# Reordering of score issue, the shared projection bank's schedule and the row lay-out DMAs in a fused adaLN attention block

A Trainium2 kernel in raw Bass, reviewed for correctness before it was run.

## The reference

~~~python
import numpy as np
import jax
import jax.numpy as jnp
def _softmax(x, axis=-1):
    return jax.nn.softmax(x, axis=axis)
def _gelu(x):
    return jax.nn.gelu(x, approximate=True)
def _silu(x):
    return jax.nn.silu(x)
def _sigmoid(x):
    return jax.nn.sigmoid(x)
def _layernorm(x, axis=-1, eps=1e-05):
    m = jnp.mean(x, axis=axis, keepdims=True)
    v = jnp.var(x, axis=axis, keepdims=True)
    return (x - m) / jnp.sqrt(v + eps)
def _scatter_add(tgt, idx, src, axis=0):
    return tgt.at[idx].add(src)
def _segment_sum(src, seg, n):
    return jax.ops.segment_sum(src, seg, n)
kernel_name = 'mk_adaln_d1_jaxref_r8_e801e7'
def setup_inputs(seed: int=0):
    np.random.seed(seed)
    _w = jnp.asarray
    def _L0_attn_setup():
        import jax, jax.numpy as jnp
        import numpy as np
        from math import sqrt
        EMBED = 128
        HEADS = 16
        key = jax.random.key(seed)
        k1, k2, k3, k4, k5 = jax.random.split(key, 5)
        x = jax.random.normal(k1, (2, 256, EMBED), dtype=jnp.float32)
        s = 1.0 / sqrt(EMBED)
        W_qkv = jax.random.normal(k2, (EMBED, 3 * EMBED), dtype=jnp.float32) * s
        b_qkv = jax.random.normal(k3, (3 * EMBED,), dtype=jnp.float32) * 0.01
        W_out = jax.random.normal(k4, (EMBED, EMBED), dtype=jnp.float32) * s
        b_out = jax.random.normal(k5, (EMBED,), dtype=jnp.float32) * 0.01
        return {'x': x, 'W_qkv': W_qkv, 'b_qkv': b_qkv, 'W_out': W_out, 'b_out': b_out}
    _L0_attn_in = _L0_attn_setup()
    def _L0_ffn_setup():
        import jax, jax.numpy as jnp
        import numpy as np
        BLOCK_SIZE = 32
        FP6_E2M3_MAX = 7.5
        def _build_fp6_e2m3_grid():
            vals = set()
            for bits in range(64):
                s = bits >> 5 & 1
                e = bits >> 3 & 3
                m = bits & 7
                v = m / 8.0 if e == 0 else (1.0 + m / 8.0) * 2.0 ** (e - 1)
                vals.add(-v if s else v)
            return np.array(sorted(vals), dtype=np.float32)
        _GRID = jnp.asarray(_build_fp6_e2m3_grid())
        def _nearest_on_grid(x, grid):
            idx = jnp.clip(jnp.searchsorted(grid, x), 0, grid.shape[0] - 1)
            idx_lo = jnp.maximum(idx - 1, 0)
            v_hi = grid[idx]
            v_lo = grid[idx_lo]
            return jnp.where(jnp.abs(x - v_lo) <= jnp.abs(x - v_hi), v_lo, v_hi)
        def _mx_quantize(t, eps=1e-30):
            rows, K = t.shape
            blocks = t.reshape(rows, K // BLOCK_SIZE, BLOCK_SIZE)
            scales = jnp.maximum(jnp.max(jnp.abs(blocks), axis=-1) / FP6_E2M3_MAX, eps)
            q = _nearest_on_grid(blocks / scales[..., None], _GRID)
            return (q, scales)
        key = jax.random.key(seed)
        k1, k2, k3 = jax.random.split(key, 3)
        x = jax.random.normal(k1, (8, 1024, 128), dtype=jnp.float32)
        weight = jax.random.normal(k2, (128, 128), dtype=jnp.float32) * 0.02
        bias = jax.random.normal(k3, (128,), dtype=jnp.float32) * 0.02
        return {'x': x, 'weight': weight, 'bias': bias}
    _L0_ffn_in = _L0_ffn_setup()
    _L0_c = _w((lambda *s: np.random.randn(*s).astype(np.float32) * 0.05)(16, 128))
    _L0_wmod = _w((lambda *s: np.random.randn(*s).astype(np.float32) * 0.05)(128, 6 * 128) * 128 ** (-0.5))
    _d = {'L0_attn_x': _L0_attn_in['x'], 'L0_attn_W_qkv': _L0_attn_in['W_qkv'], 'L0_attn_b_qkv': _L0_attn_in['b_qkv'], 'L0_attn_W_out': _L0_attn_in['W_out'], 'L0_attn_b_out': _L0_attn_in['b_out'], 'L0_ffn_weight': _L0_ffn_in['weight'], 'L0_ffn_bias': _L0_ffn_in['bias'], 'L0_c': _L0_c, 'L0_wmod': _L0_wmod}
    _x0 = _d['L0_attn_x']
    _d['L0_attn_x'] = jax.random.normal(jax.random.fold_in(jax.random.key(seed), 1), (16, 256, 128), dtype=_x0.dtype)
    del _x0
    return _d
def reference(L0_attn_x, L0_attn_W_qkv, L0_attn_b_qkv, L0_attn_W_out, L0_attn_b_out, L0_ffn_weight, L0_ffn_bias, L0_c, L0_wmod):
    def _L0_attn_ref(x, W_qkv, b_qkv, W_out, b_out):
        import jax, jax.numpy as jnp
        import numpy as np
        from math import sqrt
        EMBED = 128
        HEADS = 16
        B, N, E = x.shape
        H = HEADS
        d = E // H
        qkv = x @ W_qkv + b_qkv
        q, k, v = jnp.split(qkv, 3, axis=2)
        q = q.reshape(B, N, H, d)
        k = k.reshape(B, N, H, d)
        v = v.reshape(B, N, H, d)
        energy = jnp.einsum('bqhe,bkhe->bqhk', q, k)
        attn = jax.nn.softmax(energy, axis=-1) / sqrt(E)
        out = jnp.einsum('bihv,bvhd->bihd', attn, v)
        out = out.reshape(B, N, E)
        return out @ W_out + b_out
    def _L0_ffn_ref(x, weight, bias):
        import jax, jax.numpy as jnp
        import numpy as np
        BLOCK_SIZE = 32
        FP6_E2M3_MAX = 7.5
        def _build_fp6_e2m3_grid():
            vals = set()
            for bits in range(64):
                s = bits >> 5 & 1
                e = bits >> 3 & 3
                m = bits & 7
                v = m / 8.0 if e == 0 else (1.0 + m / 8.0) * 2.0 ** (e - 1)
                vals.add(-v if s else v)
            return np.array(sorted(vals), dtype=np.float32)
        _GRID = jnp.asarray(_build_fp6_e2m3_grid())
        def _nearest_on_grid(x, grid):
            idx = jnp.clip(jnp.searchsorted(grid, x), 0, grid.shape[0] - 1)
            idx_lo = jnp.maximum(idx - 1, 0)
            v_hi = grid[idx]
            v_lo = grid[idx_lo]
            return jnp.where(jnp.abs(x - v_lo) <= jnp.abs(x - v_hi), v_lo, v_hi)
        def _mx_quantize(t, eps=1e-30):
            rows, K = t.shape
            blocks = t.reshape(rows, K // BLOCK_SIZE, BLOCK_SIZE)
            scales = jnp.maximum(jnp.max(jnp.abs(blocks), axis=-1) / FP6_E2M3_MAX, eps)
            q = _nearest_on_grid(blocks / scales[..., None], _GRID)
            return (q, scales)
        batch_shape = x.shape[:-1]
        in_features = x.shape[-1]
        x2 = x.astype(jnp.float32).reshape(-1, in_features)
        w2 = weight.astype(jnp.float32)
        xq, xs = _mx_quantize(x2)
        wq, ws = _mx_quantize(w2)
        xd = (xq * xs[..., None]).reshape(x2.shape)
        wd = (wq * ws[..., None]).reshape(w2.shape)
        out = xd @ wd.T + bias
        return out.reshape(*batch_shape, -1)
    x = L0_attn_x
    mod = (_silu(L0_c) @ L0_wmod).reshape(L0_c.shape[0], 6, 1, -1)
    sa, ca, ga, sb, cb, gb = (mod[:, 0], mod[:, 1], mod[:, 2], mod[:, 3], mod[:, 4], mod[:, 5])
    ga = (2 * (ga >= 0) - 1) * jnp.maximum(jnp.abs(ga), 0.25)
    gb = (2 * (gb >= 0) - 1) * jnp.maximum(jnp.abs(gb), 0.25)
    h = _layernorm(x, axis=-1) * (1 + ca) + sa
    x = x + ga * _L0_attn_ref(h, L0_attn_W_qkv, L0_attn_b_qkv, L0_attn_W_out, L0_attn_b_out)
    h = _layernorm(x, axis=-1) * (1 + cb) + sb
    x = x + gb * _L0_ffn_ref(h, L0_ffn_weight, L0_ffn_bias)
    return x
_drawn_inputs = setup_inputs
def setup_inputs(seed=0):
    import zlib
    import numpy as np
    out = dict(_drawn_inputs(seed))
    spreads = {}
    factors = {'L0_attn_W_qkv': 5.749,
     'L0_attn_b_qkv': 8.0,
     'L0_attn_W_out': 5.742,
     'L0_attn_b_out': 27.312,
     'L0_ffn_bias': 8.0}
    for name, (base, spread) in spreads.items():
        noise = np.random.default_rng([zlib.crc32(name.encode()), seed]).standard_normal(out[name].shape)
        drawn = base * np.exp(spread * noise) if base else spread * noise
        out[name] = jnp.asarray(drawn.astype(out[name].dtype))
    for name, factor in factors.items():
        out[name] = (out[name] * factor).astype(out[name].dtype)
    return out
~~~

## The kernel before

This version passed the check below.

Parts that the change does not touch are left out, as marked.

~~~python
from contextlib import ExitStack
import concourse.bass as bass
from concourse import mybir
F32 = mybir.dt.float32
F32R = mybir.dt.float32r
FP8 = mybir.dt.float8e4
ALU = mybir.AluOpType
ACT = mybir.ActivationFunctionType
AX_X = mybir.AxisListType.X
P = 128
NB = 16
T = 256
QT = T // P
E = 128
H = 16
D = E // H
NPAIR = NB // 2
TP = 2 * T
BLK = 32
NBLK = QT * E // BLK
FP6_MAX = 7.5
SUB = 64.0
SCALE_FLOOR = 1e-30
LN_EPS = 1e-5
HALF = H // 2
QUAD = 4 * D
ROWS1 = 62
ROWS2 = 64
LEAD = 20
RING = 3
MODB_RING = 4
P1_BANKS = 3
HEAD = [8 * (u // 8) + 2 * (u % 4) + (u % 8) // 4 for u in range(16)]
def adaln_block(nc, x, w_qkv, b_qkv, w_out, b_out, w_ffn, b_ffn, cond, w_mod, out):
    mod_rows_dram = nc.dram_tensor("mod_rows_dram", [NB, 4 * E], F32, kind="Internal").ap()
    parts_dram = nc.dram_tensor("parts_dram", [NPAIR, 2, P, 4, TP], F32, kind="Internal").ap()
    with ExitStack() as ctx:
        def sb(name, shape, dt=F32):
            return ctx.enter_context(nc.sbuf_tensor(name, shape, dt))
        def ps(name, shape):
            return ctx.enter_context(nc.psum_tensor(name, shape, F32))
        def sem(name):
            return ctx.enter_context(nc.semaphore(name))
# ... lines 44 to 155 left out
        xT_full = sem("xT_full")
        hT_saved = sem("hT_saved")
        q_full = sem("q_full")
        q_saved = sem("q_saved")
        k_full = sem("k_full")
        k_saved = sem("k_saved")
        low_ready = sem("low_ready")
        parts_stored = [sem("q_parts_stored"), sem("k_parts_stored")]
        laid_out = [sem(f"laid_out{i}") for i in range(RING)]
        v_full = sem("v_full")
        v_saved = sem("v_saved")
        p1_full = sem("p1_full")
        max_done = sem("max_done")
        max_high = sem("max_high")
        max_split = sem("max_split")
        maxT_full = sem("maxT_full")
        maxT_saved = sem("maxT_saved")
        max_placed = [sem("max_placed0"), sem("max_placed1")]
        p2_full = sem("p2_full")
# ... lines 175 to 210 left out
        def pre_pair(b):
            if b == -3 or b == -2:
                return b + 3
            return (b + 3) // 2 if b % 2 and 1 <= b <= 2 * NPAIR - 5 else None
        def low_pair(b):
            return (b + 3) // 2 if b % 2 and -1 <= b <= 2 * NPAIR - 5 else None
        def norm_pair(b):
            return (b + 4) // 2 if b % 2 == 0 and -4 <= b <= 2 * NPAIR - 6 else None
        def has(b):
            return 0 <= b < NB
        def at1(b, s):
            return divmod(16 * b + s + LEAD, 16)
        def has1(b, s):
            return has(at1(b, s)[0])
        STEPS = range(-4, NB + 2)
        x_tok = x.rearrange("b (p t) e -> p b t e", t=QT)
# ... lines 227 to 245 left out
        def quantise(eng, b):
# ... lines 247 to 251 left out
            eng.tensor_tensor(blocks(hd), blocks(hq), sc64[:, :].unsqueeze(2).to_broadcast([P, NBLK, BLK]),
                              ALU.mult).then_inc(hd_ready, 1)
        def low_part(eng, p, kind, saved):
            wait(eng, (saved, 2 * p + 2))
            eng.tensor_tensor(qk_parts[:, p % 2, kind, 1, :], qk_full_sb[:, kind, :],
                              qk_parts[:, p % 2, kind, 0, :].bitcast(F32), ALU.subtract).then_inc(low_ready, 1)
        def lay_out(eng, p, kind, r):
            wait(eng, (parts_stored[kind], 16 * (1 + kind) * (p + 1)), (p2_full, 16 * 2 * (p - RING + 1)))
            if p < RING:
                eng.wait_ge(rows_filled[p], 2)
            rows = q_rows if kind == 0 else k_rows
            by_row = parts_dram[p, kind].rearrange("(i r d) q t -> r (d q) i t", r=2, d=D)
            dst = rows[64 * r:64 * r + QUAD, p % RING, :, :, :].rearrange("a i e t -> a i (e t)")
            eng.dma_start(dst.bitcast(F32), by_row[r]).then_inc(laid_out[p % RING], 16)
        block = ctx.enter_context(nc.Block())
        @block.sync
        def _(sp):
            sp.dma_start(c_sb[:, :], cond).then_inc(c_loaded, 16)
            sp.dma_start(x_all[:, 0:2, :, :], x_tok[:, 0:2]).then_inc(x_in[0], 16)
            sp.dma_start(wmod_sb[:, :], w_mod).then_inc(wmod_loaded, 16)
            sp.dma_start(wqkv_sb[:, :], w_qkv).then_inc(wqkv_loaded, 16)
            for n in range(3):
                sp.dma_start(bqkv_col[:, n:n + 1], b_qkv[n * E:(n + 1) * E].rearrange("(p a) -> p a", a=1)
                             ).then_inc(wqkv_loaded, 16)
            sp.dma_start(x_all[:, 2:4, :, :], x_tok[:, 2:4]).then_inc(x_in[1], 16)
            for dst, src in ((wout_raw[:, :], w_out), (wf_sb[:, :], w_ffn)):
                sp.dma_start(dst, src).then_inc(weights_loaded, 16)
            for dst, src in ((bout_bc, b_out), (bffn_bc, b_ffn)):
                sp.dma_start(dst[:, :], src.rearrange("(a n) -> a n", a=1).to_broadcast([P, E])
                             ).then_inc(weights_loaded, 16)
            sp.dma_start(x_all[:, 4:NB, :, :], x_tok[:, 4:NB]).then_inc(x_in[2], 16)
            def store_parts(p, kind):
                wait(sp, (low_ready, 2 * p + 1 + kind))
                if kind == 0:
                    src = qk_parts[:, p % 2, 0, :, :].bitcast(F32).unsqueeze(1).to_broadcast([P, 2, 2, TP])
                    sp.dma_start(parts_dram[p, 0].rearrange("a (u v) t -> a u v t", v=2), src
                                 ).then_inc(parts_stored[0], 16)
                else:
                    for part in range(2):
                        src = qk_parts[:, p % 2, 1, part:part + 1, :].bitcast(F32).to_broadcast([P, 2, TP])
                        sp.dma_start(parts_dram[p, 1, :, 2 * part:2 * part + 2, :], src
                                     ).then_inc(parts_stored[1], 16)
            def place_max(b, half):
                wait(sp, (maxT_saved, 2 * b + half + 1))
                for r in range(2):
                    sp.dma_start(q_rows[64 * r + ROWS1:64 * r + ROWS2, b // 2 % RING, 4 * half:4 * half + 4,
                                        b % 2, :].bitcast(F32),
                                 maxT[8 * r:8 * r + 8, half, :].bitcast(F32)).then_inc(max_placed[half], 16)
            def load_modb(b):
                was = b - MODB_RING + 1
                wait(sp, (h2_ready, was), (wf_b_ready, was), (bffn_b_ready, was))
                sp.dma_start(modb[:, b % MODB_RING, :, :].rearrange("p a n -> p (a n)"),
                             mod_rows_dram[b:b + 1, :].to_broadcast([P, 4 * E])).then_inc(modb_in[b % MODB_RING], 16)
            def store(b):
                wait(sp, (out_ready, b + 1))
                sp.dma_start(out_tok[:, b:b + 1].rearrange("p a t e -> p (a t) e"), out_sb[:, :, :]
                             ).then_inc(out_stored, 16)
            store_parts(0, 0)
            store_parts(0, 1)
            for kind in range(2):
                for r in range(2):
                    lay_out(sp, 0, kind, r)
            sp.wait_ge(rows_ready, 1)
            sp.dma_start(mod_rows_dram, mod_rows[:, :, :].rearrange("b a n -> b (a n)")).then_inc(rows_stored, 16)
            for b in range(-1, NB + 2):
                p = low_pair(b)
                if b == -1:
                    sp.wait_ge(rows_stored, 16)
                    load_modb(0)
                if has(b + 1) and b >= 0:
                    load_modb(b + 1)
                if has(b - 2):
                    store(b - 2)
                if p is not None:
                    store_parts(p, 0)
                    store_parts(p, 1)
                if has(b + 1):
                    place_max(b + 1, 0)
                if p is not None:
                    lay_out(sp, p, 0, 0)
                    lay_out(sp, p, 1, 0)
                if has(b + 1):
                    place_max(b + 1, 1)
            sp.wait_ge(out_stored, 16 * NB)
        @block.gpsimd
        def _(pool):
            pool.memset(ident[:, :], 0.0).then_inc(ident_zero, 1)
            pool.wait_ge(ident_zero, 1)
            pool.affine_select(out=ident[:, :], in_=ident[:, :], compare_op=ALU.not_equal, fill=1.0, base=0,
                               pattern=[[-1, P]], channel_multiplier=1).then_inc(ident_ready, 1)
            pool.memset(minus_half[:, :], -0.5).then_inc(minus_half_ready, 1)
            pool.wait_ge(ident_ready, 1)
            pool.tensor_copy(ident_r[:, :], ident[:, :]).then_inc(ident_r_ready, 1)
            pool.memset(k_rows[:, 0, :, :, :].bitcast(F32), 1.0).then_inc(rows_filled[0], 1)
            def split_max(b, half):
                wait(pool, (max_done, 16 * b + 8 * half + 8), (maxT_full, 2 * b + half))
                pool.tensor_copy(max_parts[:, :, :, 0, :], neg_max[:, half, :, :, :]).then_inc(max_high, 1)
                wait(pool, (max_high, 2 * b + half + 1))
                pool.tensor_tensor(max_parts[:, :, :, 1, :], neg_max[:, half, :, :, :],
                                   max_parts[:, :, :, 0, :].bitcast(F32), ALU.subtract).then_inc(max_split, 1)
            def normalise1(p, e):
                if e == 0:
                    wait(pool, (stats1_ready, p + 1), (xT_full, p))
                    pool.tensor_tensor(rstd1[:, :], ve1[:, :], minus_half[:, :], ALU.pow).then_inc(rstd1_ready, 1)
                    wait(pool, (rstd1_ready, p + 1))
                for n in range(QT * e, QT * e + QT):
                    ins = pool.tensor_scalar(xhat[:, n, :], x_all[:, 2 * p + n // 2, n % 2, :], nm1[:, n:n + 1],
                                             rstd1[:, n:n + 1], ALU.add, ALU.mult)
                if e == 1:
                    ins.then_inc(xhat_ready, 1)
            def invert_deviation(b):
                wait(pool, (stats2_ready, b + 1))
                pool.tensor_tensor(rstd2[:, :], ve2[:, :], minus_half[:, 0:QT], ALU.pow).then_inc(rstd2_ready, 1)
            def ffn_weights(b):
                wait(pool, (f_full, b), (x1b_ready, b))
                pool.tensor_tensor(wf_b[:, :], wfT[:, :], modb[:, b % MODB_RING, 3, :], ALU.mult
                                   ).then_inc(wf_b_ready, 1)
                pool.tensor_tensor(bffn_b[:, :], bffn_bc[:, :], modb[:, b % MODB_RING, 3, :], ALU.mult
                                   ).then_inc(bffn_b_ready, 1)
            def residual2(b):
                wait(pool, (bffn_b_ready, b + 1), (out_ready, b))
                pool.tensor_tensor(x1b[:, :, :], x1[:, :, :], bffn_b[:, :].unsqueeze(1).to_broadcast([P, QT, E]),
                                   ALU.add).then_inc(x1b_ready, 1)
            def attn_weights(b):
                wait(pool, modb_ready(b), (y_full, b - 1))
                pool.tensor_tensor(wout_b[:, b % 2, :], wout_sc[:, :], modb[:, b % MODB_RING, 0, :], ALU.mult
                                   ).then_inc(wout_b_ready, 1)
                pool.tensor_tensor(bias_b[:, :], attn_bias[:, :], modb[:, b % MODB_RING, 0, :], ALU.mult
                                   ).then_inc(bias_b_ready, 1)
                wait(pool, (bias_b_ready, b + 1), x_ready(b // 2), (x1_ready, b - 1))
                pool.tensor_tensor(x_res[:, b % 2, :, :], x_all[:, b, :, :],
                                   bias_b[:, :].unsqueeze(1).to_broadcast([P, QT, E]), ALU.add
                                   ).then_inc(x_res_ready, 1)
            pool.wait_ge(minus_half_ready, 1)
            for b in STEPS:
                if b == 0:
# ... lines 388 to 390 left out
                if has(b + 1):
                    split_max(b + 1, 0)
                if low_pair(b) is not None:
                    low_part(pool, low_pair(b), 0, q_saved)
                    low_part(pool, low_pair(b), 1, k_saved)
                if has(b):
                    attn_weights(b)
                if norm_pair(b) is not None:
                    normalise1(norm_pair(b), 0)
                if has(b - 1):
# ... lines 401 to 403 left out
                if has(b + 1):
                    split_max(b + 1, 1)
                if norm_pair(b) is not None:
                    normalise1(norm_pair(b), 1)
                if has(b - 1):
# ... lines 409 to 414 left out
        def _(act):
            def fill_q(slot):
                act.activation(q_rows[:, slot, :, :, :], ident[:, 0:1].to_broadcast([P, HALF * TP]).rearrange(
                    "p (i e t) -> p i e t", i=HALF, e=2), ACT.Copy, scale=0.0).then_inc(rows_filled[slot], 1)
            act.wait_ge(c_loaded, 16)
            act.activation(c_exp[:, :], c_sb[:, :], ACT.Exp, scale=-1.0).then_inc(cexp_ready, 1)
            act.wait_ge(ident_ready, 1)
            fill_q(0)
            act.wait_ge(modT_ready, 1)
            act.wait_ge(wqkv_loaded, 16 * 4)
            def save_hT(p):
                for e in range(2):
                    wait(act, (xT_full, p + 1), (v_full, 2 * p - 2))
                    col = slice(2 * p + e, 2 * p + e + 1)
                    act.activation(hT[:, p % 2, e * T:(e + 1) * T], ps_pre[:, e * T:(e + 1) * T], ACT.Identity,
                                   scale=scaleT[:, col], bias=shiftT[:, col]).then_inc(hT_saved, 1)
            def save_qk(p, kind, full, saved, bank=ps_pre):
                wait(act, (full, p + 1), (low_ready, 2 * p), (parts_stored[kind], 16 * (1 + kind) * (p - 1)))
                bias = bqkv_col[:, kind:kind + 1]
                act.activation(qk_full_sb[:, kind, :], bank[:, :], ACT.Identity, bias=bias).then_inc(saved, 1)
                act.activation(qk_parts[:, p % 2, kind, 0, :], bank[:, :], ACT.Identity, bias=bias
                               ).then_inc(saved, 1)
            def save_v(b):
                wait(act, (v_full, b + 1), (pv_done, 4 * (b - 1)))
                act.activation(v_aug[:, b % 2, :, 0:3:2, 0:D],
                               ps_pre[:, 0:T].rearrange("p (n r d) -> p n r d", r=2, d=D), ACT.Copy
                               ).then_inc(v_saved, 1)
            def save_maxT(b, half):
                wait(act, (maxT_full, 2 * b + half + 1), (max_placed[half], 32 * b))
                act.activation(maxT[:, half, :], ps_pre[0:16, 0:T], ACT.Copy).then_inc(maxT_saved, 1)
            def exponentials(b, u):
                v = u // 4
                needs = [(p2_full, 16 * b + u + 1)]
                if u % 4 == 0:
                    needs.append((pv_done, 4 * b + v - 1))
                wait(act, *needs)
                act.activation(probs[:, v % 2, u % 4, :], ps_p2[:, u % 2, :], ACT.Exp).then_inc(exp_done, 1)
            def save(b, full, reader, dst, src, saved, per=1):
                wait(act, (full, per * (b + 1)), (reader, b))
                act.activation(dst, src, ACT.Copy).then_inc(saved, 1)
            for b in STEPS:
                pre = pre_pair(b)
                for s in range(16):
                    if has(b):
                        exponentials(b, s)
                    if s == 1 and pre is not None:
                        save_hT(pre)
                    if s == 1 and has(b - 1):
                        save(b - 1, pv_done, o_full, oT[:, :], ps_o[:, :], oT_saved, 4)
                    if s == 2 and has(b - 2):
                        save(b - 2, hdT_full, f_full, hdT[:, :], ps_post[:, 0:T], hdT_saved)
                    if s == 3 and pre is not None:
                        save_qk(pre, 0, q_full, q_saved)
                    if s == 5 and pre is not None:
                        save_qk(pre, 1, k_full, k_saved, ps_post if pre < 2 else ps_pre)
                    if s == 5 and has(b - 1):
                        save(b - 1, onT_full, y_full, onT[:, :], ps_post[:, 0:T], onT_saved)
                    if s == 7 and has(b + 1):
                        save_v(b + 1)
                    if s == 8 and has(b + 1):
                        save_maxT(b + 1, 0)
                    if s in (11, 12) and low_pair(b) is not None:
                        lay_out(act, low_pair(b), s - 11, 1)
                    if s == 12 and b == -3:
                        fill_q(1)
                    if s == 14 and has(b + 1):
                        save_maxT(b + 1, 1)
        @block.vector
        def _(dve):
            done = [0]
            def step(ins):
                done[0] += 1
                ins.then_inc(dve_setup, 1)
                return done[0]
            dve.wait_ge(cexp_ready, 1)
            n = step(dve.tensor_scalar(c_den[:, :], c_exp[:, :], 1.0, None, ALU.add))
            dve.wait_ge(dve_setup, n)
            n = step(dve.reciprocal(c_sig[:, :], c_den[:, :]))
            dve.wait_ge(dve_setup, n)
            dve.tensor_tensor(c_silu[:, :], c_sb[:, :], c_sig[:, :], ALU.mult).then_inc(silu_ready, 1)
            def finish_stats(mv, nm, ve, aggregated, value):
                wait(dve, (aggregated, value))
                dve.tensor_scalar(nm[:, :], mv[:, :, 0], -1.0, None, ALU.mult)
                return dve.tensor_scalar(ve[:, :], mv[:, :, 1], LN_EPS, None, ALU.add)
            def stats1(p):
                wait(dve, x_ready(p), (xhat_ready, p))
                for n in range(4):
                    ins = dve.bn_stats(st1[:, n, :], x_all[:, 2 * p + n // 2, n % 2, :])
                ins.then_inc(st1_done, 1)
            def aggregate1(p):
                wait(dve, (st1_done, p + 1))
                for n in range(4):
                    ins = dve.bn_aggr(mv1[:, n, :], st1[:, n, :])
                ins.then_inc(aggregated1, 1)
                finish_stats(mv1, nm1, ve1, aggregated1, p + 1).then_inc(stats1_ready, 1)
            stats1(0)
            aggregate1(0)
            dve.wait_ge(cT_full, 1)
            dve.tensor_copy(cT[:, :], ps_pre[:, 0:NB]).then_inc(cT_ready, 1)
            dve.wait_ge(mod_full, 1)
            dve.tensor_copy(shiftT[:, :], ps_post[:, 0:NB])
            dve.tensor_scalar(scaleT[:, :], ps_post[:, NB:2 * NB], 1.0, None, ALU.add).then_inc(modT_ready, 1)
            dve.memset(v_aug[:, :, :, 0:3:2, D:2 * D], 1.0)
            dve.memset(v_aug[:, :, :, 1, :], 0.0).then_inc(pads_dve, 1)
            stats1(1)
            aggregate1(1)
            low_part(dve, 0, 0, q_saved)
            low_part(dve, 0, 1, k_saved)
            dve.wait_ge(rows_full, 1)
            rows_psum = ps_o[0:NB, :].rearrange("b (a n) -> b a n", a=4)
            n = step(dve.tensor_copy(rows_raw[:, :, :], rows_psum))
            dve.wait_ge(dve_setup, n)
            step(dve.tensor_scalar(rows_sign[:, :, :], rows_raw[:, :, :], 0.0, 2.0, ALU.is_ge, ALU.mult))
            step(dve.tensor_scalar(rows_neg[:, :, :], rows_raw[:, :, :], -1.0, None, ALU.mult))
            dve.tensor_copy(mod_rows[:, 1, :], rows_raw[:, 1, :])
            dve.tensor_scalar(mod_rows[:, 2, :], rows_raw[:, 2, :], 1.0, None, ALU.add)
            dve.wait_ge(dve_setup, done[0])
            step(dve.tensor_scalar(rows_sgn2[:, :, :], rows_sign[:, :, :], 1.0, None, ALU.subtract))
            n = step(dve.tensor_tensor(rows_abs[:, :, :], rows_raw[:, :, :], rows_neg[:, :, :], ALU.max))
            dve.wait_ge(dve_setup, n)
            n = step(dve.tensor_scalar(rows_mag[:, :, :], rows_abs[:, :, :], 0.25, None, ALU.max))
            dve.wait_ge(dve_setup, n)
            dve.tensor_tensor(mod_rows[:, 0:4:3, :], rows_sgn2[:, 0:4:3, :], rows_mag[:, 0:4:3, :], ALU.mult
# ... lines 538 to 553 left out
            n = step(dve.memset(ones_bc[:, :], 1.0))
            dve.tensor_scalar(wout_sc[:, :], wout_raw[:, :], float(E) ** -0.5, None, ALU.mult)
            dve.wait_ge(dve_setup, n)
            dve.tensor_scalar(bv_bc[:, :], ones_bc[:, :], bqkv_col[:, 2:3], None, ALU.mult
                              ).then_inc(bv_ready, 1)
            def maxima(b, s):
# ... lines 560 to 607 left out
            for b in STEPS:
                norm = norm_pair(b)
                for s in range(16):
                    if has1(b, s):
                        maxima(*at1(b, s))
                    if s == 8 and b == -1:
                        dve.wait_ge(const_full, 1)
# ... lines 615 to 624 left out
                    if s == 8 and has(b - 1):
                        stats2(b - 1)
                    if s == 4 and norm is not None and norm > 1:
                        stats1(norm)
                    if s == 5 and norm is not None and norm > 1:
                        aggregate1(norm)
                    if s == 14 and has(b - 1):
# ... lines 632 to 639 left out
        def _(pe):
            pe.wait_ge(ident_ready, 1)
            pe.wait_ge(silu_ready, 1)
            pe.transpose(ps_pre[:, 0:NB], c_silu[:, :], ident[0:NB, 0:NB]).then_inc(cT_full, 1)
            pe.wait_ge(cT_ready, 1)
            pe.wait_ge(wmod_loaded, 16)
            for n in range(2):
                ins = pe.matmul(ps_post[:, n * NB:(n + 1) * NB], wmod_sb[:, n * E:(n + 1) * E], cT[:, :],
                                start=True, stop=True)
            ins.then_inc(mod_full, 1)
            pe.matmul(ps_o[0:NB, :], cT[:, :], wmod_sb[:, 2 * E:6 * E], start=True, stop=True
                      ).then_inc(rows_full, 1)
            pe.wait_ge(wqkv_loaded, 16 * 4)
            def before_scores1(b, s):
                wait(pe, (max_done, 16 * b + s + 1 - P1_BANKS))
                if s == 0 and b % 2 == 0:
                    wait(pe, (laid_out[b // 2 % RING], 64 * (b // 2 // RING + 1)))
            def scores1(b, s, t):
                h = HEAD[s]
                r, i, slot, e = h % 2, h // 2, b // 2 % RING, b % 2
                ins = pe.matmul(ps_p1[:, (16 * b + s) % P1_BANKS, t * T:(t + 1) * T],
                                q_rows[64 * r:64 * r + ROWS1, slot, i, e, t * P:(t + 1) * P],
                                k_rows[64 * r:64 * r + ROWS1, slot, i, e, :], start=True, stop=True)
                if t == QT - 1:
                    ins.then_inc(p1_full, 1)
            def before_scores2(b, u):
                wait(pe, (exp_done, 16 * b + u - 1))
                if u % HALF == 0:
                    wait(pe, (max_placed[u // HALF], 32 * (b + 1)))
            def scores2(b, u, t):
                h = HEAD[u]
                r, i, slot, e = h % 2, h // 2, b // 2 % RING, b % 2
                ins = pe.matmul(ps_p2[:, u % 2, t * T:(t + 1) * T],
                                k_rows[64 * r:64 * r + ROWS2, slot, i, e, t * P:(t + 1) * P],
                                q_rows[64 * r:64 * r + ROWS2, slot, i, e, :], start=True, stop=True)
                if t == QT - 1:
                    ins.then_inc(p2_full, 1)
            def values(b, v, tiles=range(QT)):
                half, r = v // 2, v % 2
                wait(pe, (exp_done, 16 * b + 4 * v + 4))
                if v == 0:
                    wait(pe, (v_saved, b + 1), (o_ready, b))
                for t in tiles:
                    for j in range(4):
                        at = v_aug[:, b % 2, t * (H // 2) + 4 * half + j, :, :].rearrange("p c d -> p (c d)")
                        ins = pe.matmul(ps_o[32 * j:32 * j + 32, half * T:(half + 1) * T],
                                        at[:, 2 * D * r:2 * D * r + 32], probs[:, v % 2, j, t * T:(t + 1) * T],
                                        start=(r == 0 and t == 0), stop=(r == 1 and t == QT - 1))
                if t == QT - 1:
                    ins.then_inc(pv_done, 1)
            def transpose_x(p, b):
                wait(pe, (xhat_ready, p + 1), (maxT_saved, 2 * (b + 1)))
                if p == 1:
                    pe.wait_ge(q_saved, 2)
                for n in range(4):
                    ins = pe.transpose(ps_pre[:, n * P:(n + 1) * P], xhat[:, n, :], ident[:, :])
                ins.then_inc(xT_full, 1)
            def project_v(b, *before):
                wait(pe, (hT_saved, 2 * (b // 2 + 1)), (maxT_saved, 2 * b), *before)
                if b == 0:
                    pe.wait_ge(q_saved, 4)
                for t in range(QT):
                    at = b % 2 * T + t * P
                    ins = pe.matmul(ps_pre[:, t * P:(t + 1) * P], hT[:, b // 2 % 2, at:at + P],
                                    wqkv_sb[:, 2 * E:3 * E], start=True, stop=True)
                ins.then_inc(v_full, 1)
            def project_qk(p, kind, full, bank, *before):
                wait(pe, (hT_saved, 2 * p + 2), *before)
                pe.matmul(bank[:, :], wqkv_sb[:, kind * E:(kind + 1) * E], hT[:, p % 2, :], start=True, stop=True
                          ).then_inc(full, 1)
            def transpose_max(b, half, *before):
                wait(pe, (max_split, 2 * b + half + 1), *before)
                for t in range(QT):
                    ins = pe.matmul(ps_pre[0:2 * HALF, t * P:(t + 1) * P],
                                    max_parts[:, t, :, :, :].rearrange("p r a j -> p (r a j)"), ident_r[:, :],
                                    start=True, stop=True)
                ins.then_inc(maxT_full, 1)
            def transpose_o(b):
                wait(pe, (oT_saved, b + 1))
                for t in range(QT):
                    for half in range(2):
                        ins = pe.transpose(ps_o[:, t * T + half * P:t * T + (half + 1) * P],
                                           oT[:, half * T + t * P:half * T + (t + 1) * P], ident[:, :])
                ins.then_inc(o_full, 1)
            def transpose_norm(b):
                wait(pe, (o_ready, b + 1), (out_ready, b))
                for t in range(QT):
                    ins = pe.transpose(ps_post[:, t * P:(t + 1) * P], o_norm[:, t, :], ident[:, :])
                ins.then_inc(onT_full, 1)
            def project_out(b):
                wait(pe, (onT_saved, b + 1), (wout_b_ready, b + 1))
                for t in range(QT):
                    ins = pe.matmul(ps_post[:, t * P:(t + 1) * P], onT[:, t * P:(t + 1) * P], wout_b[:, b % 2, :],
                                    start=True, stop=True)
                ins.then_inc(y_full, 1)
            def transpose_hd(b):
                wait(pe, (hd_ready, b + 1), (x1_ready, b + 1))
                for t in range(QT):
                    ins = pe.transpose(ps_post[:, t * P:(t + 1) * P], hd[:, t, :], ident[:, :])
                ins.then_inc(hdT_full, 1)
            def linear(b):
                wait(pe, (hdT_saved, b + 1), (wf_b_ready, b + 1))
                for t in range(QT):
                    ins = pe.matmul(ps_post[:, t * P:(t + 1) * P], hdT[:, t * P:(t + 1) * P], wf_b[:, :],
                                    start=True, stop=True)
                ins.then_inc(f_full, 1)
            for b in STEPS:
                pre = pre_pair(b)
                if b == -1:
                    pe.wait_ge(ident_r_ready, 1)
                if b == 0:
                    pe.wait_ge(const_ready, 1)
                    pe.wait_ge(rows_ready, 1)
                    pe.wait_ge(pads_dve, 1)
                for s in range(16):
                    if has1(b, s):
                        before_scores1(*at1(b, s))
                        scores1(*at1(b, s), 0)
                    if has(b):
                        before_scores2(b, s)
                        scores2(b, s, 0)
                    if has1(b, s):
                        scores1(*at1(b, s), 1)
                    if has(b):
                        scores2(b, s, 1)
                    if s == 7 and b == -1:
                        pe.wait_ge(bv_ready, 1)
                        pe.wait_ge(wfd_ready, 1)
                        pe.transpose(ps_p2[:, 0, 0:E], wf_d[:, :], ident[:, :])
                        pe.matmul(ps_p2[:, 1, 0:E], bv_bc[:, :], wout_sc[:, :], start=True, stop=True
                                  ).then_inc(const_full, 1)
                    if s == 0 and pre is not None:
                        transpose_x(pre, b)
                    if s == 1 and has(b - 1):
                        values(b - 1, 3)
                    if s == 1 and has(b - 2):
                        transpose_hd(b - 2)
                    if s == 2 and pre is not None:
                        project_qk(pre, 0, q_full, ps_pre)
                    if s == 3 and has(b - 1):
                        transpose_o(b - 1)
                    if s == 3 and has(b - 2):
                        linear(b - 2)
                    if s == 4 and pre is not None:
                        if pre < 2:
                            project_qk(pre, 1, k_full, ps_post, (modT_ready, 1), (k_saved, 2 * pre))
                        else:
                            project_qk(pre, 1, k_full, ps_pre, (q_saved, 2 * (pre + 1)))
                    if s == 5 and has(b - 1):
                        transpose_norm(b - 1)
                    if s == 6 and has(b):
                        values(b, 0)
                    if s == 6 and has(b - 1):
                        project_out(b - 1)
                    if s == 7 and has(b + 1):
                        project_v(b + 1, (k_saved, 2 * (pre + 1) if pre is not None else 0))
                    if s == 8 and has(b + 1):
                        transpose_max(b + 1, 0, (v_saved, b + 2))
                    if s == 10 and has(b):
                        values(b, 1)
                    if s == 14 and has(b + 1):
                        transpose_max(b + 1, 1, (maxT_saved, 2 * b + 3))
                    if s == 13 and has(b):
                        values(b, 2)
_INS = ['L0_attn_x', 'L0_attn_W_qkv', 'L0_attn_b_qkv', 'L0_attn_W_out', 'L0_attn_b_out', 'L0_ffn_weight',
        'L0_ffn_bias', 'L0_c', 'L0_wmod']
_OUTS = [((16, 256, 128), 'float32')]
def kernel(**inputs):
    import numpy as _np
    import concourse.bacc as _bacc
    from concourse import mybir as _mybir
    from concourse.bass_utils import run_bass_kernel_spmd as _run
    nc = _bacc.Bacc("TRN2", target_bir_lowering=False, num_devices=1)
    arrays, args = {}, []
    for name in _INS:
        a = _np.ascontiguousarray(inputs[name])
        arrays[f"in_{name}_dram"] = a
        args.append(nc.dram_tensor(f"in_{name}_dram", a.shape, _mybir.dt.from_np(a.dtype), kind="ExternalInput").ap())
    for i, (shape, dtype) in enumerate(_OUTS):
        dt = _mybir.dt.from_np(_np.dtype(dtype))
        args.append(nc.dram_tensor(f"out_{i}_dram", shape, dt, kind="ExternalOutput").ap())
    adaln_block(nc, *args)
    r = _run(nc, [arrays], core_ids=[0])
    got = tuple(r.results[0][f"out_{i}_dram"] for i in range(len(_OUTS)))
    return got[0]
~~~

## The change

The change issues the two score matmul streams for two heads at a time on even steps, so that the tensor engine works in longer runs. In the shared bank `ps_pre`, the first transposed-maxima half of the next batch now comes before that batch's V projection. The V projection and its save move from step 7 to step 11. All four row lay-out DMAs of a pair go to the sync queue, which relieves the scalar engine of issuing two of them.

~~~diff
--- before.py
+++ after.py
@@ -327,10 +327,11 @@
                     store_parts(p, 1)
                 if has(b + 1):
                     place_max(b + 1, 0)
                 if p is not None:
-                    lay_out(sp, p, 0, 0)
-                    lay_out(sp, p, 1, 0)
+                    for kind in range(2):
+                        for r in range(2):
+                            lay_out(sp, p, kind, r)
                 if has(b + 1):
                     place_max(b + 1, 1)
             sp.wait_ge(out_stored, 16 * NB)
         @block.gpsimd
@@ -468,14 +469,12 @@
                     if s == 5 and pre is not None:
                         save_qk(pre, 1, k_full, k_saved, ps_post if pre < 2 else ps_pre)
                     if s == 5 and has(b - 1):
                         save(b - 1, onT_full, y_full, onT[:, :], ps_post[:, 0:T], onT_saved)
-                    if s == 7 and has(b + 1):
-                        save_v(b + 1)
                     if s == 8 and has(b + 1):
                         save_maxT(b + 1, 0)
-                    if s in (11, 12) and low_pair(b) is not None:
-                        lay_out(act, low_pair(b), s - 11, 1)
+                    if s == 11 and has(b + 1):
+                        save_v(b + 1)
                     if s == 12 and b == -3:
                         fill_q(1)
                     if s == 14 and has(b + 1):
                         save_maxT(b + 1, 1)
@@ -694,9 +693,9 @@
                 for n in range(4):
                     ins = pe.transpose(ps_pre[:, n * P:(n + 1) * P], xhat[:, n, :], ident[:, :])
                 ins.then_inc(xT_full, 1)
             def project_v(b, *before):
-                wait(pe, (hT_saved, 2 * (b // 2 + 1)), (maxT_saved, 2 * b), *before)
+                wait(pe, (hT_saved, 2 * (b // 2 + 1)), *before)
                 if b == 0:
                     pe.wait_ge(q_saved, 4)
                 for t in range(QT):
                     at = b % 2 * T + t * P
@@ -751,18 +750,19 @@
                     pe.wait_ge(const_ready, 1)
                     pe.wait_ge(rows_ready, 1)
                     pe.wait_ge(pads_dve, 1)
                 for s in range(16):
-                    if has1(b, s):
-                        before_scores1(*at1(b, s))
-                        scores1(*at1(b, s), 0)
-                    if has(b):
-                        before_scores2(b, s)
-                        scores2(b, s, 0)
-                    if has1(b, s):
-                        scores1(*at1(b, s), 1)
-                    if has(b):
-                        scores2(b, s, 1)
+                    for u in (s, s + 1) if s % 2 == 0 else ():
+                        if has1(b, u):
+                            before_scores1(*at1(b, u))
+                            scores1(*at1(b, u), 0)
+                        if has(b):
+                            before_scores2(b, u)
+                            scores2(b, u, 0)
+                        if has1(b, u):
+                            scores1(*at1(b, u), 1)
+                        if has(b):
+                            scores2(b, u, 1)
                     if s == 7 and b == -1:
                         pe.wait_ge(bv_ready, 1)
                         pe.wait_ge(wfd_ready, 1)
                         pe.transpose(ps_p2[:, 0, 0:E], wf_d[:, :], ident[:, :])
@@ -790,16 +790,16 @@
                     if s == 6 and has(b):
                         values(b, 0)
                     if s == 6 and has(b - 1):
                         project_out(b - 1)
-                    if s == 7 and has(b + 1):
-                        project_v(b + 1, (k_saved, 2 * (pre + 1) if pre is not None else 0))
                     if s == 8 and has(b + 1):
-                        transpose_max(b + 1, 0, (v_saved, b + 2))
+                        transpose_max(b + 1, 0, (k_saved, 2 * (pre + 1) if pre is not None else 0))
                     if s == 10 and has(b):
                         values(b, 1)
+                    if s == 11 and has(b + 1):
+                        project_v(b + 1, (maxT_saved, 2 * b + 3))
                     if s == 14 and has(b + 1):
-                        transpose_max(b + 1, 1, (maxT_saved, 2 * b + 3))
+                        transpose_max(b + 1, 1, (v_saved, b + 2))
                     if s == 13 and has(b):
                         values(b, 2)
 _INS = ['L0_attn_x', 'L0_attn_W_qkv', 'L0_attn_b_qkv', 'L0_attn_W_out', 'L0_attn_b_out', 'L0_ffn_weight',
         'L0_ffn_bias', 'L0_c', 'L0_wmod']
~~~

## The check

The check is the build for the chip, then a run in the instruction-level simulator with its race detector on. The run must end, and the outputs must be finite and agree with the reference within bounds. The ways it can end:

A. it passes
B. a data race: two accesses to the same memory (SBUF, PSUM or DRAM) that nothing orders, a PSUM bank conflict among them
C. a semaphore race: a wait that different increments can meet, or an increment or clear that is not ordered with a wait and can change what the wait sees
D. deadlock or hang: instructions wait on each other for ever, whether the build finds the cycle, the simulator stops, or the run times out
E. NaN or inf turns up in an output or on the way
F. wrong values: finite, but they differ from the reference by more than the check allows
G. a read of memory that was never written or still holds another tile's data, or an access out of bounds
H. the build refuses the kernel: no space, an operand or instruction that the hardware rules do not allow, or a check of the builder such as low-precision accumulation
I. the chip stops the program with an error

## The review, before the run

**`ps_pre`, the riskiest buffer.** One bank carries transposed x, q, k, V and both maxima halves in turn, so each writer must wait for the reader before it. The new order within a step is `transpose_x`, q, k, maxima half 0, V, maxima half 1.

- V waits `(maxT_saved, 2 * b + 3)`, which is the save of half 0 of batch b+1. Correct.
- Half 1 waits `(v_saved, b + 2)`. Correct.
- The next `transpose_x` waits `maxT_saved, 2 * (b + 1)`. Correct.
- Half 0 now opens the sequence. It waits only `max_split` and `(k_saved, 2 * (pre + 1) if pre is not None else 0)`.

For odd b from 1 to 11, `pre` exists, and `k_saved` covers the last read of the bank.

For b >= 0 with `pre` None, the last reader is `save_maxT(b, 1)`, and the removed `(maxT_saved, 2 * b)` used to cover it. PE has by then passed `before_scores2(b, 9)`, which is `exp_done >= 16b+8`. Those exponentials follow that save in ACT's program order, so the edge survives.

For b = -1, `pre_pair(-1)` is None, so the wait is `k_saved >= 0`, which is empty. The last reader of `ps_pre` is `save_qk(1, 0)` at ACT step b=-2, s=3. It reads all 512 columns twice and brings `q_saved` to 4. Pair 1's k goes through `ps_post`. The line `if b == 0: pe.wait_ge(q_saved, 4)` still sits in `project_v`, which is no longer the first writer. `transpose_max(0, 0)` now writes `ps_pre[0:16, 0:256]` before PE reaches that wait.

Possible indirect orderings:
- `max_split >= 1` comes from Pool's `split_max(0, 0)`, which needs `max_done >= 8`. Pool's `low_part(1, ...)`, which does wait `q_saved` 4, comes after `split_max(0, 0)`.
- `max_done` comes from `p1_full`, which needs `laid_out[0] >= 64`. That leads to the parts of pair 0, whose `low_part(dve, 0, ...)` needs only `q_saved >= 2` and `k_saved >= 2`.
- PE's `project_qk(1, 1, ...)` waits `hT_saved` 4, `modT_ready` and `k_saved` 2. ACT signals all its part of this before or independently of the q save of pair 1.
- `exp_done` does not help, because no exponentials run before b = 0.
- `bv_ready` and `wfd_ready` come from DVE setup; the visible part reaches only pair 0's saves.

No visible chain orders ACT's read before PE's write. In time they are probably microseconds apart, since two DMA round trips lie between, so the values would likely be right. An ordering-based detector should still report it. The Trainium skill's PSUM page asks for semaphore guards by bank and quadrant, and this pair shares quadrant 0.

**Paired scores.** `scores2(b, s+1)` at even s needs `exp_done >= 16b+s`, so ACT must have finished its other work through step s-2. That work needs PE only through step s-2, already issued. `scores1` at flat index F+s+1 needs maxima through step s-2. Bank reuse (`% P1_BANKS`, `u % 2`) remains guarded. The pair at s=0 needs exp 15 of the previous batch, which needs half 1 from PE s=14, already issued. No cycle found.

**`probs`, `v_aug`.** `save_v(b+1)` at s=11 waits `pv_done >= 4b`, met by `values(b-1, 3)` at s=1. `values(b+1, 0)` waits `v_saved, b + 2`. Safe.

**`hT`.** `save_hT(p)` waits `v_full >= 2p-2`. The last such projection is at b=2p-4, s=11, before ACT's b=2p-3, s=1. Safe.

**Lay-out on SP.** Four DMAs of 16 still make 64 per pair. Each waits `parts_stored`, `p2_full` and, for the first ring, `rows_filled`. Pair p is laid out at b=2p-3 and first read at b=2p-2, s=12. `place_max(b+1, 1)` is queued behind it but is not needed until s=8 of the next batch. `save_qk` has its own `parts_stored` wait, so removing ACT's lay-out waits loses no guard there.

**Shapes, numerics, initialisation.** No operand changes, so there is no new build, dtype or NaN exposure.

The least trusted place is `transpose_max(b + 1, 0, ...)` at b = -1.

A 0.10, B 0.82, C 0.02, D 0.03, E 0.005, F 0.015, G 0.005, H 0.003, I 0.002

Forecast: B

## The result

The version failed with a data race.

~~~text
PsumBankConflict: PSUM bank conflict (core 0): PE WRITE(ps_pre) and the earlier Activation READ(ps_pre) both use PSUM bank 7, partitions 0-31, and nothing orders them: the earlier instruction is Activation instruction #13 and engine PE is only synchronized with Activation instructions through #11. Two engines may not access one 2048-byte PSUM bank within the same 32-partition quadrant at the same time, reads included and whether or not their bytes overlap (here partitions 0-127 on Activation and 0-15 on PE): the bank is one single-ported RAM per partition and the hardware does not arbitrate. On trn2 the NEFF runs to completion and NRT reports TRAINIUM_NC_ERROR_TYPE_PSUM_COLLISION (NRT_EXEC_COMPLETED_WITH_ERR, code 1004), a colliding read can return corrupted data and a colliding Activation or DVE write is mostly dropped; measured for every pairing of a PE write, an Activation read or write and a DVE read or write in one block, clean across quadrants and across banks. Order the two with a semaphore wait, or put them on different banks. (neuron-cc's scheduler fences such pairs, in a pass concourse does not run; Tile serializes the accesses to each PSUM bank.)
Prior Instruction I-1119 : ACT Activation out=[dt.float32r@qk_parts_set+2048:[[4096, 128], [1, 512]]] in=[dt.float32@ps_pre_set:[[512, 128], [1, 512]], dt.float32@bqkv_col_set:[[3, 128], [1, 1]], 1, 0] func=ActivationFunctionType.Identity  update:S[q_saved]++1
Current Instruction I-3332 :  PE Matmult wait:S[max_split]>=1 out=[dt.float32@ps_pre_set:[[512, 16], [1, 128]]] in=[dt.float32r@ident_r_set:[[128, 128], [1, 128]], dt.float32r@max_parts_set:[[32, 128], [1, 16]]] start_tensor_calc=True stop_tensor_calc=True tile_size=(128, 32) tile_position=(0, 0) 
~~~

## The repair

A later version passed the same check. Against the failing version:

~~~diff
--- before.py
+++ after.py
@@ -689,20 +689,18 @@
             def transpose_x(p, b):
                 wait(pe, (xhat_ready, p + 1), (maxT_saved, 2 * (b + 1)))
                 if p == 1:
                     pe.wait_ge(q_saved, 2)
                 for n in range(4):
                     ins = pe.transpose(ps_pre[:, n * P:(n + 1) * P], xhat[:, n, :], ident[:, :])
                 ins.then_inc(xT_full, 1)
             def project_v(b, *before):
                 wait(pe, (hT_saved, 2 * (b // 2 + 1)), *before)
-                if b == 0:
-                    pe.wait_ge(q_saved, 4)
                 for t in range(QT):
                     at = b % 2 * T + t * P
                     ins = pe.matmul(ps_pre[:, t * P:(t + 1) * P], hT[:, b // 2 % 2, at:at + P],
                                     wqkv_sb[:, 2 * E:3 * E], start=True, stop=True)
                 ins.then_inc(v_full, 1)
             def project_qk(p, kind, full, bank, *before):
                 wait(pe, (hT_saved, 2 * p + 2), *before)
                 pe.matmul(bank[:, :], wqkv_sb[:, kind * E:(kind + 1) * E], hT[:, p % 2, :], start=True, stop=True
                           ).then_inc(full, 1)
@@ -786,19 +784,20 @@
                         else:
                             project_qk(pre, 1, k_full, ps_pre, (q_saved, 2 * (pre + 1)))
                     if s == 5 and has(b - 1):
                         transpose_norm(b - 1)
                     if s == 6 and has(b):
                         values(b, 0)
                     if s == 6 and has(b - 1):
                         project_out(b - 1)
                     if s == 8 and has(b + 1):
-                        transpose_max(b + 1, 0, (k_saved, 2 * (pre + 1) if pre is not None else 0))
+                        transpose_max(b + 1, 0, (k_saved, 2 * (pre + 1) if pre is not None else 0),
+                                      (q_saved, 4 if b == -1 else 0))
                     if s == 10 and has(b):
                         values(b, 1)
                     if s == 11 and has(b + 1):
                         project_v(b + 1, (maxT_saved, 2 * b + 3))
                     if s == 14 and has(b + 1):
                         transpose_max(b + 1, 1, (v_saved, b + 2))
                     if s == 13 and has(b):
                         values(b, 2)
 _INS = ['L0_attn_x', 'L0_attn_W_qkv', 'L0_attn_b_qkv', 'L0_attn_W_out', 'L0_attn_b_out', 'L0_ffn_weight',
~~~

## Which parts matter

Each of these was run through the same check:

- only the part of the repair at lines 698 to 699 (from `if b == 0:`) of the failing version: failed with a data race, as before
- only the part of the repair at lines 795 to 795 (from `transpose_max(b + 1, 0, (k_saved, 2 * (pre + 1) if pre is not None els`) of the failing version: passed the check

## Why

**The fault.** The swap put `transpose_max(b + 1, 0, ...)`, still at s = 8, ahead of `project_v(b + 1, ...)`, which moved from s = 7 to s = 11. The wait that protected the reuse of `ps_pre` after pair 1's q save stayed behind in `project_v`:

    if b == 0:
        pe.wait_ge(q_saved, 4)

Before the change, PE ran `project_v(0, ...)` at loop trip b = -1, s = 7. Every later PE write, including the maxima transpose at s = 8, inherited that wait by program order. After the change, the maxima transpose of batch 0 comes first and carries only `max_split` and `(k_saved, 2 * (pre + 1) if pre is not None else 0)`. `pre_pair(-1)` fails the test `1 <= b` and returns None, so the second wait asks for 0 and orders nothing.

**The two instructions.** The later one waits `S[max_split]>=1` and writes 16 partitions at the start of `ps_pre`. With `2 * b + half + 1` equal to 1, it is the t = 0 matmul of `transpose_max(0, 0)`.

The earlier one reads all 512 columns of `ps_pre`, writes `qk_parts_set+2048` and increments `q_saved`. In rows of 4096 elements, offset 2048 is p % 2 = 1, kind 0, part 0. It is therefore the second activation of `save_qk(1, 0, ...)`.

**The numbers.** Counting ACT's activations from 1 gives:
- the exponential of `c_sb`: #1
- `fill_q(0)`: #2
- pair 0's hT: #3 and #4
- pair 0's q: #5 and #6
- pair 0's k: #7 and #8
- `fill_q(1)`: #9
- pair 1's hT: #10 and #11
- pair 1's q: #12 and #13

The message says #13, with PE synchronised through #11. PE's highest ACT wait up to there is `hT_saved` at 2 * 1 + 2 = 4 in `project_qk(1, ...)`, which is #11.

The path through the scores adds nothing later. It starts from the parts of pair 0, whose `low_part` waits need only `q_saved` 2 (#6) and `k_saved` 2 (#8). On Pool, the `low_part` calls of pair 1 do wait for later saves, but they stand after `split_max(0, 0)`, so `max_split` 1 does not carry them.

**The repair.** The line that counts adds `(q_saved, 4 if b == -1 else 0)` to the half-0 transpose. `save_qk` increments `q_saved` twice per pair, so 4 means that #13 has completed. The bank's last reader is then done before PE writes. Pair 1's k is read from `ps_post`, so no later read of `ps_pre` is pending. This is a real ordering edge and cures the fault; it does not merely silence the check.

The runs of parts agree. That line alone passed. Removing the wait from `project_v` alone failed as before. The removal is tidying: once the s = 8 transpose has waited for `q_saved` 4, the wait at s = 11 is redundant.

The paired scores, the lay-out DMAs moved to the sync queue and the later V projection remain in the passing version, so none of them had to be undone.

**Not settled.** The reported conflict is the one the run stopped on. No values were compared, and how far apart in time the two accesses fall is not shown. Some lines of the kernel are left out, but the message itself states that no edge beyond #11 exists.

## On a chip

The hazard would be real on a chip if PE's write overlapped ACT's read: the Trainium skill's "PSUM — Partial Sum Buffer" says that two engines in one bank and quadrant are not arbitrated, that the run ends with status 1004, and that colliding reads mostly return wrong data. Whether they overlap depends on the time the path through DRAM, scores and maxima takes against ACT's saves, which no run shown measured, so harm may be rare or absent at this timing.

## The review in hindsight

The review was right, and named the pair of instructions that the tool reported. The deciding step was to take the new first one of the reordered `ps_pre` writers and evaluate its wait at the edge: "`pre_pair(-1)` is None, so the wait is `k_saved >= 0`, which is empty." It then noticed that `pe.wait_ge(q_saved, 4)` sat in a function that now runs later, and followed the indirect paths through Pool, DVE and the DMAs before ruling them out.

One step was right but less exact than it could have been: "ACT signals all its part of this before or independently of the q save of pair 1". Counting ACT's activations would have given #11 against #13 directly.

The remark that the accesses are "probably microseconds apart" also leaves out `fill_q(1)`. It stands on ACT between pair 0's k save and pair 1's saves and delays the read while the DMAs for pair 0 may already run. Neither point affects the forecast.

## What to carry to other kernels

When the users of a shared PSUM bank are reordered, move the waits that guard the bank with the position and not with the function, and leave the waits on a function's own operands with it: the wait on the bank's previous reader belongs to whichever writer now comes first. Evaluate that writer's waits at the prologue trips, where a conditional wait can fall to 0 and a special case such as `if b == 0` may sit in a function that now runs too late. Then check that a semaphore path reaches the exact last reader. An earlier instruction on the same engine is not enough, since here PE was ordered through #11 and the reader was #13.
